# Decoder layer with linear attention, feed-forward, softmax cross-attention and routed experts

A Trainium2 kernel in raw Bass, and a series of changes to it. Each change is traced through the code, then its result is given.

The kernel runs one decoder layer over 16 blocks of 128 tokens, with one program per engine inside `nc.Block()` and named semaphores as the only order between engines. In cross-attention the tensor, scalar and vector engines each loop over 64 units: `scores`, an exponential into the four-slot ring `EXPS`, and `times_v`, while row maxima are prepared `LEAD` = 12 units ahead and transposed through bank 7 of `ps`. Groups of four finished blocks are normalised into `X2`, a view of `KVS`, and each of their tokens is given one of eight expert numbers. `ranks` counts positions by matmul into bank 7, `place` reads them, and Pool scatters the rows to DRAM with indirect DMAs. The expert slots then run in dynamic loops, with weights loaded under `ld_exp`.

## The inputs

The reference program's inputs, by name, type and shape:

~~~text
x: float32 [16, 128, 128]
ctx_1024: float32 [16, 128, 128]
L0_attn_gamma1: float32 [128]
L0_attn_beta1: float32 [128]
L0_attn_wq: float32 [128, 16, 8]
L0_attn_wk: float32 [128, 16, 8]
L0_attn_wv: float32 [128, 16, 8]
L0_attn_wo: float32 [16, 8, 128]
L0_attn_w1: float32 [128, 512]
L0_attn_b1: float32 [512]
L0_attn_w2: float32 [512, 128]
L0_attn_b2: float32 [128]
L0_xattn_q_w: float32 [128, 128]
L0_xattn_q_b: float32 [128]
L0_xattn_kv_w: float32 [256, 128]
L0_xattn_kv_b: float32 [256]
L0_xattn_qn_w: float32 [8]
L0_xattn_qn_b: float32 [8]
L0_xattn_kn_w: float32 [8]
L0_xattn_kn_b: float32 [8]
L0_xattn_out_w: float32 [128, 128]
L0_xattn_out_b: float32 [128]
L0_ffn_W1: float32 [8, 128, 512]
L0_ffn_b1: float32 [8, 512]
L0_ffn_W2: float32 [8, 512, 128]
L0_ffn_b2: float32 [8, 128]
~~~

## The kernel

This version passes the check below. Parts that the changes do not touch are left out, as marked.

~~~python
from contextlib import ExitStack
import numpy as np
import concourse.bass as bass
from concourse import mybir
F32 = mybir.dt.float32
BF16 = mybir.dt.bfloat16
I32 = mybir.dt.int32
U32 = mybir.dt.uint32
ALU = mybir.AluOpType
ACT = mybir.ActivationFunctionType
AX = mybir.AxisListType
P = 128
B = 16
H = 16
HD = 8
GB = 4
G = B // GB
W = GB * P
NTOK = B * P
NF = 4
NE = 8
SLOTS = B + NE - 1
BLOCK = 3
REGION = NTOK + BLOCK * P
BLOCKS = NTOK // (BLOCK * P) + NE
ROW = P + 4
STAB = 0.001
LN_EXP = "natural_log_exp_and_others"
NO_TOKEN = 65536.0
TERMS_K = (0, 0, 0, 1, 1, 2)
TERMS_Q = (0, 1, 2, 0, 1, 0)
KROWS = HD * len(TERMS_K)
LEAD = 12
RING = 4
TILE = 32
PAIR = 3 * (HD + 1)
HALF = 64
CONSTS = ("ident", "center", "mean8", "same_head", "rotate", "cos", "sin", "lower", "ones", "row0")
XS_SEMS = 5
SMALL = 224
def block_sem(n):
    return n * XS_SEMS // BLOCKS
# ... lines 43 to 69 left out
def decoder_layer(nc, x, ctx_in, attn_w, w1, w2, col_params, row_params, xw, eW1, eb1, eW2, eb2, consts, ones_row,
                  out):
    packed_scr = [nc.dram_tensor(f"{n}_packed_scratch", (2, HD, len(TERMS_K), HD, NTOK), BF16).ap() for n in "kq"]
    sorted_scr = nc.dram_tensor("sorted_scratch", (NE * REGION, ROW), F32).ap()
    out_rows = out.rearrange("b s e -> (b s) e")
    with ExitStack() as ctx:
        def sb(name, shape, dt=F32):
            return ctx.enter_context(nc.sbuf_tensor(name, shape, dt))
        def sem(name):
            return ctx.enter_context(nc.semaphore(name))
        X = sb("X", [P, NTOK])
        N = sb("N", [P, NTOK])
        LNT = sb("LNT", [P, NTOK])
        QP = sb("QP", [P, NTOK])
        KP = sb("KP", [P, NTOK])
        V = sb("V", [P, NTOK])
        ADD = sb("ADD", [P, NTOK])
        CTX = sb("CTX", [P, NTOK])
        KVS = sb("KVS", [P, B, P + H])
        PART = sb("PART", [P, 2, 3, W], BF16)
        QPK = sb("QPK", [P, H // 2, NTOK], BF16)
        KPK = sb("KPK", [P, H // 2, NTOK], BF16)
# ... lines 92 to 95 left out
        KN = ew1_f[:, 0:NTOK]
        KQ = ew1_f[:, NTOK:2 * NTOK]
        KS = ew2_f[:, 0:NTOK]
        VA = [sb("VA", [P, B // 2 * H // 2 * PAIR + TILE]), ew2_f[:, NTOK:NTOK + B // 2 * H // 2 * PAIR + TILE]]
        VAUG = [t[:, 0:B // 2 * H // 2 * PAIR].rearrange("p (b i d) -> p b i d", b=B // 2, i=H // 2) for t in VA]
        OT = V[:, 0:W].rearrange("p (r w) -> p r w", r=2)
        EXPS = CTX[:, :].rearrange("p (r w) -> p r w", r=4)
        qpk_f = QPK[:, :, :].rearrange("p i t -> p (i t)").bitcast(F32)
        kpk_f = KPK[:, :, :].rearrange("p i t -> p (i t)").bitcast(F32)
        CTXT = qpk_f[:, 4096:6144]
        HT = [qpk_f.rearrange("p (c w) -> p c w", c=NF)[:, :, NTOK // 8:NTOK // 8 + W],
              KVS[:, :, :].rearrange("p b e -> p (b e)")[:, 0:NF * W].rearrange("p (c w) -> p c w", c=NF)]
        X2 = KVS[:, :, 0:ROW]
        XS = kpk_f[:, 0:BLOCK * BLOCKS * ROW].rearrange("p (s r) -> p s r", r=ROW)
        XST = qpk_f[:, 0:BLOCK * BLOCKS * P]
        HE = kpk_f[:, BLOCK * BLOCKS * ROW:BLOCK * BLOCKS * ROW + 2 * NF * P].rearrange("p (c t) -> p c t", c=2 * NF)
        C = sb("C", [P, len(CONSTS) * P + SMALL])
        K = {n: C[:, i * P:(i + 1) * P] for i, n in enumerate(CONSTS)}
# ... lines 114 to 119 left out
        WA = sb("WA", [P, 4, P])
        WQ, WK, WV, WO = (WA[:, n, :] for n in range(4))
        W1 = sb("W1", [P, NF * P])
        W2 = sb("W2", [P, NF, P])
        XW = sb("XW", [P, 4, P])
        XWT = sb("XWT", [P, 4, P])
        cols = sb("cols", [P, 18])
        GAMMA, BETA, QB, KB, QNW, QNB, KNW, KNB = (cols[:, i:i + 1] for i in range(8))
        QBC, KBC = cols[:, 16:17], cols[:, 17:18]
# ... lines 129 to 137 left out
        RD = sb("RD", [P, B, H])
        M = sb("M", [P, RING, H])
        NEGM = sb("NEGM", [H, RING, P], BF16)
# ... lines 141 to 143 left out
        OH = sb("OH", [P, B, NE])
        CUM = sb("CUM", [P, B + 1, NE])
# ... lines 146 to 156 left out
        XBS = ADD[:, 0:P]
        RES = ADD[:, P:3 * P].rearrange("p (a e) -> p a e", a=2)
        OUTN = ADD[:, 3 * P:4 * P]
# ... lines 160 to 163 left out
        ps = ctx.enter_context(nc.psum_tensor("ps", [P, 8, W], F32))
        def cs(g):
            return slice(g * W, (g + 1) * W)
        def blk(t, b):
            return t[:, b * P:(b + 1) * P]
        def rows_of(t, g):
            return t[:, cs(g)].rearrange("p (b e) -> p b e", b=GB)
        def bank_rows(bank):
            return ps[:, bank, :].rearrange("p (b e) -> p b e", b=GB)
        def head_bank(t, g):
            return ((1, 1, 2, 3)[g] if t else (6 if g < G - 1 else 0))
        def var_bank(t, g):
            return (0, 0, 4, 5)[g] if t else (7 if g < G - 1 else 1)
        def x1_bank(g):
            return (0, 0, 4, 5)[g]
        def rot_bank(g):
            return (1, 6, 4, 6)[g]
        SQ = (KQ, QP); RS = (KS, KP); NORMED = (KN, V)
# ... lines 182 to 188 left out
        ld_small = sem("ld_small")
        ld_exp = sem("ld_exp")
        ld_ones = sem("ld_ones")
        s_mv = [sem(f"s_mv{n}") for n in range(3)]
# ... lines 193 to 220 left out
        s_scr = [[sem(f"s_scr_{n}{i}") for i in range(2)] for n in "kq"]
        s_pack = [[sem(f"s_pack_k{g}") for g in range(G)], [sem(f"s_pack_q{g}") for g in range(G)]]
        s_qc = sem("s_qc"); s_rot = sem("s_rot"); s_t1 = sem("s_t1"); s_t2 = sem("s_t2"); s_qh = sem("s_qh")
        s_sm = sem("s_sm"); s_max = sem("s_max")
        s_mT = sem("s_mT"); s_negm = sem("s_negm")
        s_mrow = [sem(f"s_mrow{n}") for n in range(RING)]
        s_sc = sem("s_sc"); s_exp = sem("s_exp"); s_pv = sem("s_pv")
        s_otc = sem("s_otc"); s_otT = sem("s_otT")
        s_rd2 = sem("s_rd2"); s_on = sem("s_on")
        s_oT = sem("s_oT"); s_oTs = sem("s_oTs"); s_pr = sem("s_pr"); s_y2 = sem("s_y2"); s_x2 = sem("s_x2")
        s_x2id = sem("s_x2id")
        s_rt = sem("s_rt"); s_rt_pool = sem("s_rt_pool")
        s_oh = sem("s_oh"); s_rank = sem("s_rank")
        s_ranked = sem("s_ranked"); s_pos = sem("s_pos"); s_free = sem("s_free"); s_cnt = sem("s_cnt")
        s_fillm = sem("s_fillm"); s_sort = sem("s_sort"); s_pad = sem("s_pad"); s_rows = sem("s_rows"); s_xs = [sem(f"s_xs{n}") for n in range(XS_SEMS)]
        s_xsT = sem("s_xsT"); s_xst = sem("s_xst")
        s_eb2 = sem("s_eb2")
        s_h = sem("s_h"); s_ha = sem("s_ha"); s_hb = sem("s_hb"); s_ye = sem("s_ye")
        s_xb = sem("s_xb"); s_res = sem("s_res"); s_est = sem("s_est"); s_emv = sem("s_emv")
        s_elv = sem("s_elv"); s_ers = sem("s_ers"); s_outn = sem("s_outn")
        s_next = sem("s_next"); s_out = sem("s_out")
        def registers(values, engine, low, high):
            return nc.values_load_multi_w_load_instructions(
                values, engines=[engine], min_val=low, max_val=high)[1]
        def first_slots(engine):
            return registers(cnti[0:1, 1, :], engine, 0, SLOTS)
        def places(engine):
            return registers(shifti[0:1, :], engine, 0, BLOCK * BLOCKS - SLOTS)
        block = ctx.enter_context(nc.Block())
        @block.sync
        def _(sp):
# ... lines 252 to 266 left out
            def write_parts(t, g):
                for n in range(3):
                    sp.wait_ge((s_hi, s_mid, s_lo)[n][t], g + 1)
                    for m in [m for m, part in enumerate((TERMS_K, TERMS_Q)[t]) if part == n]:
                        sp.dma_start(packed_scr[t][:, :, m, :, cs(g)].rearrange("r d i s -> (r d) i s"), PART[:, g % 2, n, :]).then_inc(s_scr[t][g % 2], 16)
            def read_packed(t, g):
                sp.wait_ge(s_scr[t][g % 2], 16 * len(TERMS_K) * (g // 2 + 1))
                if t == 1 and g == 1:
                    sp.wait_ge(s_f2, 3)
                for r in range(2):
                    sp.dma_start((KPK, QPK)[t][HALF * r:HALF * r + KROWS, :, cs(g)],
                                 packed_scr[t][r].rearrange("d m i s -> (d m) i s")[:, :, cs(g)]).then_inc(s_pack[t][g], 16)
# ... lines 279 to 284 left out
            sp.wait_ge(s_kc, G)
            sp.wait_ge(s_v2, G)
            sp.dma_start(EB1[:, :, :], eb1).then_inc(ld_exp, 16)
            sp.dma_start(EW1[:, :, :], eW1.rearrange("e d f -> d e f")).then_inc(ld_exp, 16)
            for g in range(G):
                write_parts(1, g)
                read_packed(1, g)
            sp.wait_ge(s_f2, G)
            eW2_rows = eW2.rearrange("e (c p) d -> p e c d", p=P)
            sp.dma_start(EW2[:, 0:NE // 2, :, :], eW2_rows[:, 0:NE // 2]).then_inc(ld_exp, 16)
            sp.wait_ge(s_pv, 4 * B)
            sp.dma_start(EW2[:, NE // 2:NE, :, :], eW2_rows[:, NE // 2:NE]).then_inc(ld_exp, 16)
            sp.wait_ge(s_fillm, 2)
            sp.wait_ge(s_free, 1)
            free = registers(cnti[0:1, 0, 0:NE], mybir.EngineType.SP, 0, (NE - 1) * REGION + NTOK)
            for h in range(NE):
                sp.dma_start(sorted_scr[bass.ds(free[h], BLOCK * P), :].rearrange("(s p) r -> p s r", p=P),
                             fill[:, None, :].to_broadcast([P, BLOCK, ROW])).then_inc(s_pad, 16)
            sp.wait_ge(s_rows, 1)
            row = registers(rowi[0:1, :], mybir.EngineType.SP, 0, NE * REGION - BLOCK * P)
            sp.wait_ge(s_sort, 16 * B)
            sp.wait_ge(s_pad, 16 * NE)
            sp.wait_ge(s_sc, 4 * B)
            for n in range(BLOCKS):
                sp.dma_start(XS[:, BLOCK * n:BLOCK * (n + 1), :],
                             sorted_scr[bass.ds(row[n], BLOCK * P), :].rearrange("(s p) r -> p s r", p=P)).then_inc(s_xs[block_sem(n)], 16)
        @block.tensor
        def _(pe):
            mm = nc.tensor.matmul
            def transposes(bank, src, g, done, k=GB):
                for j in range(k):
                    last = nc.tensor.transpose(ps[:, bank, j * P:(j + 1) * P], blk(src, g * GB + j), K["ident"])
                last.then_inc(done, 1)
            def keep_clock(n):
                for _ in range(n):
                    mm(ps[:, 7, 0:P], K["ident"], K["ident"], start=True, stop=True)
            pe.wait_ge(ld_mats, 16)
            def rows_to_features(n, g):
                pe.wait_ge(s_norm[n], g + 1)
                if g >= 2:
                    pe.wait_ge(s_lnT[n], g - 1)
                transposes(g % 2, N, g, s_nT[n])
            def qkv(g):
# ... lines 328 to 336 left out
                for i in range(2):
                    for j in range(GB):
                        last = mm(ps[:, 4 + 2 * (g % 2) + i, j * P:(j + 1) * P],
                                  blk(LNT, g * GB + j), (WK, WV)[i], start=True, stop=True)
                    last.then_inc(s_kv, 1)
            for g in range(G + 1):
# ... lines 343 to 359 left out
            def keys(g):
# ... lines 361 to 365 left out
                for j in range(GB):
                    last = mm(ps[:, var_bank(0, g), j * P:(j + 1) * P], blk(CTXT, g * GB + j), XWT[:, 2, :],
                              start=True, stop=True)
                last.then_inc(s_v2, 1)
            def variances(t, g):
                pe.wait_ge(s_sq[t], g + 1)
                if t == 0:
                    pe.wait_ge(s_vaug, g + 1)
                mm(ps[:, var_bank(t, g), :], K["mean8"], SQ[t][:, cs(g)], start=True, stop=True).then_inc(s_var[t], 1)
            pe.wait_ge(ld_const, 16)
            for g in range(G):
# ... lines 377 to 383 left out
                for j in range(GB):
                    b = g * GB + j
                    mm(ps[:, g % 2, j * P:(j + 1) * P], blk(KP, b), blk(V, b), start=True, stop=True)
                    last = mm(ps[:, 2 + g % 2, j:j + 1], blk(KP, b), K["ones"][:, 0:1], start=True, stop=True)
                last.then_inc(s_kvs, 1)
                if g == 0:
# ... lines 390 to 394 left out
            for g in range(G):
# ... lines 396 to 398 left out
                for j in range(GB):
                    b = g * GB + j
                    last = mm(ps[:, 4 + j // 2, (j % 2) * 2 * P:(j % 2) * 2 * P + P + H],
                              blk(QP, b), KVS[:, b, 0:P + H], start=True, stop=True)
                last.then_inc(s_num, 1)
                if g == 0:
# ... lines 405 to 439 left out
            def x1_T(g):
                pe.wait_ge(s_norm[2], g + 1)
                if g >= 2:
                    pe.wait_ge(s_g1, NF * G)
                transposes(x1_bank(g), N, g, s_nT[2])
            def queries(g):
                pe.wait_ge(s_lnT[2], g + 1)
                if g >= 2:
                    pe.wait_ge(s_g2, g + 1)
                mm(ps[:, head_bank(1, g), :], XWT[:, 0, :], LNT[:, cs(g)], start=True, stop=True).then_inc(s_qc, 1)
# ... lines 450 to 497 left out
            def unit(u):
                b, r = divmod(u, 4)
                return b, r % 2, r // 2
            def max_unit(u):
                b, r = divmod(u, 4)
                return b, 1 - r % 2, r // 2
# ... lines 504 to 527 left out
            def max_T(b):
                pe.wait_ge(s_max, 4 * (b + 1))
                if b >= 1:
                    pe.wait_ge(s_negm, b)
                nc.tensor.transpose(ps[0:H, 7, 0:P], M[:, b % RING, :], K["ident"]).then_inc(s_mT, 1)
            def scores(u, m):
# ... lines 534 to 546 left out
                for j in range(4):
                    last = mm(ps[:, 2 + u % 2, j * P:(j + 1) * P], KPK[HALF * par:HALF * par + KROWS + 1, 4 * half + j, t],
                              QPK[HALF * par:HALF * par + KROWS + 1, 4 * half + j, t], start=True, stop=True)
                    if j == 3:
                        last.then_inc(s_sc, 1)
                    if m < 4 * B:
                        score_for_max(m, j)
            def times_v(u):
                b, par, half = unit(u)
                pe.wait_ge(s_exp, u + 1)
                if u % 4 == 0 and b >= 2:
                    pe.wait_ge(s_otc, b - 1)
                if u == 0:
                    pe.wait_ge(s_lv[1], G)
                if u == 4:
                    pe.wait_ge(s_t2, G)
                if u == 0:
                    pe.wait_ge(s_vaug, G)
                for j in range(4):
                    c = (b % 8 * 8 + 4 * half + j) * PAIR + par * (HD + 1)
                    last = mm(ps[TILE * j:TILE * (j + 1), 5 + b % 2, half * P:(half + 1) * P], VA[b // 8][:, c:c + TILE],
                              EXPS[:, u % 4, j * P:(j + 1) * P], start=(par == 0), stop=(par == 1))
                last.then_inc(s_pv, 1)
            def results_T(b):
                pe.wait_ge(s_otc, b + 1)
                if b == 0:
                    pe.wait_ge(s_t2, 3)
                if b >= 1:
                    pe.wait_ge(s_on, b)
                if b >= GB and b % GB == 0:
                    pe.wait_ge(s_oTs, b // GB)
                if b > GB and b % GB == 1:
                    pe.wait_ge(s_y, G + b // GB)
                for j in range(2):
                    last = nc.tensor.transpose(ps[:, 4, j * P:(j + 1) * P], OT[:, b % 2, j * P:(j + 1) * P], K["ident"])
                last.then_inc(s_otT, 1)
            def rows_T(g):
                pe.wait_ge(s_on, GB * (g + 1))
                transposes(4, KP, g, s_oT)
            def ranks(g):
                pe.wait_ge(s_oh, g + 1)
                b = slice(g * GB, (g + 1) * GB)
                o = ps[:, 7, 0:GB * NE]
                mm(o, K["lower"], OH[:, b, :].rearrange("p b e -> p (b e)"), start=True, stop=False)
                last = mm(o, K["ones"], CUM[:, b, :].rearrange("p b e -> p (b e)"), start=False, stop=True)
                if g == G - 1:
                    last = mm(ps[:, 7, GB * NE:(GB + 1) * NE], K["ones"], CUM[:, B, :], start=True, stop=True)
                last.then_inc(s_rank, 1)
            def project(g):
                pe.wait_ge(s_oTs, g + 1)
                pe.wait_ge(s_on, min(GB * (g + 1) + 1, B))
                for j in range(GB):
                    last = mm(ps[:, 4, j * P:(j + 1) * P], blk(QP, g * GB + j), XWT[:, 3, :], start=True, stop=True)
                last.then_inc(s_pr, 1)
            pe.wait_ge(s_g1, NF * G)
            x1_T(2)
            keep_clock(6)
            queries(2)
            scores_for_max(0)
            keep_clock(4)
            scores_for_max(2)
            keep_clock(3)
            x1_T(3)
            variances(1, 2)
            scores_for_max(4)
            keep_clock(2)
            queries(3)
            scores_for_max(6)
            keep_clock(3)
            max_T(0)
            variances(1, 3)
            scores_for_max(8)
            pe.wait_ge(s_negm, 1)
            keep_clock(3)
            max_T(1)
            scores_for_max(10)
            pe.wait_ge(s_negm, 2)
            keep_clock(4)
            rotate(2)
            for u in range(4 * B):
                b, r = divmod(u, 4)
                scores(u, u + LEAD)
                if u >= 2:
                    times_v(u - 2)
                if u == 1:
                    rotate(3)
                if r == 0 and b >= 2:
                    results_T(b - 2)
                if r == 1 and b + 2 < B:
                    if b > 2 * GB and b % GB == 2:
                        pe.wait_ge(s_ranked, b // GB - 1)
                    max_T(b + 2)
                if r == 2 and b > GB and b % GB == 1:
                    rows_T(b // GB - 1)
                if r == 2 and b > GB and b % GB == 2:
                    project(b // GB - 1)
                if r == 3 and b > 2 * GB and b % GB == 1:
                    pe.wait_ge(s_negm, min(b + 3, B))
                    ranks(b // GB - 2)
            times_v(4 * B - 2)
            times_v(4 * B - 1)
            results_T(B - 2)
            results_T(B - 1)
            rows_T(G - 1)
            project(G - 1)
            pe.wait_ge(s_negm, B)
            ranks(G - 2)
            pe.wait_ge(s_ranked, G - 1)
            ranks(G - 1)
            pe.wait_ge(s_cnt, 1)
            reg = first_slots(mybir.EngineType.PE)
            shift = places(mybir.EngineType.PE)
            pe.wait_ge(s_max, 4 * B)
            pe.wait_ge(s_sort, 16 * B)
            keep_clock(10)
            for n in range(BLOCKS):
                if n == 0 or block_sem(n) != block_sem(n - 1):
# ... lines 664 to 671 left out
            pe.wait_ge(s_on, B)
            pe.wait_ge(ld_exp, 16 * 4)
            for h in range(NE):
                with pe.Fori(reg[h], reg[h + 1]) as t:
# ... lines 676 to 682 left out
                    for c in range(2 * NF):
                        e = (h + c // NF) % NE
                        if c % 2 == 0:
                            pe.wait_ge(s_ha if c < NF else s_hb, t * 2 + c % NF // 2 + 1)
                        last = mm(ps[:, 4, 0:P], HE[:, c, :], EW2[:, e, c % NF, :], start=(c == 0), stop=(c == 2 * NF - 1))
                    last.then_inc(s_ye, 1)
        @block.scalar
        def _(act):
            A = nc.scalar.activation
# ... lines 692 to 700 left out
            def affine_T(n, g):
                act.wait_ge(s_nT[n], g + 1)
                A(LNT[:, cs(g)], ps[:, g % 2, :], ACT.Identity, bias=BETA, scale=GAMMA).then_inc(s_lnT[n], 1)
            def square(t, g, done_mm, bias):
                act.wait_ge(done_mm, g + 1)
                if t == 1:
                    A(V[:, cs(g)], ps[:, head_bank(t, g), :], ACT.Identity, bias=bias)
                A(SQ[t][:, cs(g)], ps[:, head_bank(t, g), :], ACT.Square, bias=bias).then_inc(s_sq[t], 1)
# ... lines 709 to 713 left out
            def high_part(t, g):
                act.wait_ge((s_aff[0], s_qh)[t], g + 1)
                if g >= 2:
                    act.wait_ge(s_scr[t][g % 2], 16 * len(TERMS_K) * (g // 2))
                if t == 1 and g < 2:
                    act.wait_ge(s_scr[0][g % 2], 16 * len(TERMS_K) * (G // 2))
                nc.scalar.copy(PART[:, g % 2, 0, :], (KN, ADD)[t][:, cs(g)]).then_inc(s_hi[t], 1)
            def middle_part(t, g):
                act.wait_ge(s_r1[t], g + 1)
                nc.scalar.copy(PART[:, g % 2, 1, :], (KQ, KP)[t][:, cs(g)]).then_inc(s_mid[t], 1)
            def parts(t, g):
                high_part(t, g)
                middle_part(t, g)
            def copy_x1T(g):
                act.wait_ge(s_nT[2], g + 1)
                nc.scalar.copy(LNT[:, cs(g)], ps[:, x1_bank(g), :]).then_inc(s_lnT[2], 1)
            act.wait_ge(ld_small, 16)
            def copy_v(g):
                act.wait_ge(s_kv, 2 * g + 2)
                nc.scalar.copy(V[:, cs(g)], ps[:, 5 + 2 * (g % 2), :]).then_inc(s_v, 1)
# ... lines 734 to 765 left out
            for g in range(G + 1):
# ... lines 767 to 773 left out
                if g < G:
                    for c in range(NF):
                        act.wait_ge(s_f1, NF * g + c + 1)
                        if g >= 2 and c == 0:
                            act.wait_ge(s_f2, g - 1)
                        A(HT[g % 2][:, c, :], ps[:, 4 + c, :], ACT.Gelu, bias=B1C[:, c:c + 1]).then_inc(s_g1, 1)
# ... lines 780 to 797 left out
            def negate_max(b):
                act.wait_ge(s_mT, b + 1)
                if b >= RING:
                    act.wait_ge(s_mrow[b % RING], 16 * (b // RING))
                A(NEGM[:, b % RING, :], ps[0:H, 7, 0:P], ACT.Copy, scale=-1.0).then_inc(s_negm, 1)
                act.wait_ge(s_negm, b + 1)
                act.dma_start(QPK[KROWS:HALF + KROWS + 1:HALF, :, b * P:(b + 1) * P],
                              NEGM[:, b % RING, :]).then_inc(s_mrow[b % RING], 16)
# ... lines 806 to 816 left out
            def copy_oT(g):
                act.wait_ge(s_oT, g + 1)
                nc.scalar.copy(QP[:, cs(g)], ps[:, 4, :]).then_inc(s_oTs, 1)
            def copy_results(b):
                act.wait_ge(s_pv, 4 * (b + 1))
# ... lines 822 to 826 left out
            def inv_std_x2(g):
                act.wait_ge(s_y2, g + 1)
                b = slice(g * GB, (g + 1) * GB)
                A(lnv[:, 3, b], mv[:, 3, b, 1], ACT.Ln, bias=1e-5).then_inc(s_elv, 1)
                act.wait_ge(s_elv, g + 1)
                A(rstd[:, 3, b], lnv[:, 3, b], ACT.Exp, scale=-0.5).then_inc(s_ers, 1)
            for u in range(4 * B):
                b, r = divmod(u, 4)
                act.wait_ge(s_sc, u + 1)
                if u >= 4:
                    act.wait_ge(s_pv, u - 3)
                A(EXPS[:, u % 4, :], ps[:, 2 + u % 2, :], ACT.Exp).then_inc(s_exp, 1)
                if u == 0:
                    high_part(1, 2)
                if u == 2:
                    middle_part(1, 2)
                if u == 4:
                    high_part(1, 3)
                if u == 7:
                    middle_part(1, 3)
                if r == 1 and b + 2 < B:
                    negate_max(b + 2)
                if r == 2 and b >= 1:
                    copy_results(b - 1)
                if r == 3 and b > GB and b % GB == 1:
                    copy_oT(b // GB - 1)
                if r == 2 and b > GB and b % GB == 3:
                    inv_std_x2(b // GB - 1)
            copy_results(B - 1)
            copy_oT(G - 1)
            inv_std_x2(G - 1)
            act.wait_ge(s_cnt, 1)
            nc.scalar.preload_act_table_set(LN_EXP)
            reg = first_slots(mybir.EngineType.Activation)
            for n in range(BLOCKS):
                act.wait_ge(s_xsT, n + 1)
                nc.scalar.copy(XST[:, BLOCK * n * P:BLOCK * (n + 1) * P], ps[:, n % 2, 0:BLOCK * P]).then_inc(s_xst, 1)
            act.wait_ge(ld_exp, 16 * 4)
            def slot_inv_std(t):
                act.wait_ge(s_emv, t + 1)
                A(emv[:, 2:3], emv[:, 1:2], ACT.Ln, bias=1e-5).then_inc(s_elv, 1)
                act.wait_ge(s_elv, t + G + 1)
                A(emv[:, 3:4], emv[:, 2:3], ACT.Exp, scale=-0.5).then_inc(s_ers, 1)
            for h in range(NE):
                with act.Fori(reg[h], reg[h + 1]) as t:
                    for k in range(2):
                        act.wait_ge(s_h, t * 4 + k + 1)
# ... lines 874 to 880 left out
        def _(dve):
            ts, tt, stt = nc.vector.tensor_scalar, nc.vector.tensor_tensor, nc.vector.scalar_tensor_tensor
            n_st = [0]
            def mean_var(src, n, g, done):
                for j in range(GB):
                    b = g * GB + j
                    nc.vector.bn_stats(st[:, b, :], src(b)).then_inc(s_st, 1)
                    n_st[0] += 1
                for j in range(GB):
                    b = g * GB + j
                    dve.wait_ge(s_st, n_st[0] - GB + 1 + j)
                    last = nc.vector.bn_aggr(mv[:, n, b, :], st[:, b, :])
                last.then_inc(done, 1)
            def normalise(dst, src, n, g, ready, done):
                dve.wait_ge(ready, g + 1)
                for j in range(GB):
                    b = g * GB + j
                    last = ts(dst(b), src(b), mv[:, n, b, 0:1], rstd[:, n, b:b + 1], ALU.subtract, ALU.mult)
                last.then_inc(done, 1)
            for g in range(G + 1):
                if g < G:
                    dve.wait_ge(ld_x[g], 16)
                    mean_var(lambda b: blk(X, b), 0, g, s_mv[0])
                if g >= 1:
                    normalise(lambda b: blk(N, b), lambda b: blk(X, b), 0, g - 1, s_rstd[0], s_norm[0])
            for g in range(G):
                dve.wait_ge(s_q, g + 1)
# ... lines 908 to 910 left out
            def head_norm(t, g, bias):
                dve.wait_ge(s_rs[t], g + 1)
                if t == 0:
                    stt(out=KN[:, cs(g)], in0=ps[:, head_bank(t, g), :], scalar=bias, in1=KS[:, cs(g)],
                        op0=ALU.add, op1=ALU.mult).then_inc(s_n8[t], 1)
                else:
                    tt(V[:, cs(g)], V[:, cs(g)], KP[:, cs(g)], ALU.mult).then_inc(s_n8[t], 1)
            def values(g):
# ... lines 919 to 940 left out
            for g in range(G):
# ... lines 942 to 948 left out
                for j in range(GB):
                    b = g * GB + j
                    dve.wait_ge(s_rd1, 2 * g + j // 2 + 1)
                    o = ps[:, 4 + j // 2, (j % 2) * 2 * P:(j % 2) * 2 * P + P]
                    last = tt(blk(KP, b).rearrange("p (h d) -> p h d", d=HD), o.rearrange("p (h d) -> p h d", d=HD),
                              RD[:, b, :][:, :, None].to_broadcast([P, H, HD]), ALU.mult)
                last.then_inc(s_att, 1)
            head_norm(0, 1, KBC)
            for g in range(G):
# ... lines 958 to 961 left out
                dve.wait_ge(s_add, g + 1)
                mean_var(lambda b: blk(ADD, b), 1, g, s_mv[1])
            for g in range(G):
                normalise(lambda b: blk(N, b), lambda b: blk(ADD, b), 1, g, s_rstd[1], s_norm[1])
            head_norm(0, 2, KBC)
            values(3)
            head_norm(0, 3, KBC)
            def first_sum(g):
# ... lines 970 to 972 left out
                dve.wait_ge(s_y, g + 1)
                mean_var(lambda b: blk(LNT, b), 2, g, s_mv[2])
            def normalise_x1(g):
                normalise(lambda b: blk(N, b), lambda b: blk(LNT, b), 2, g, s_rstd[2], s_norm[2])
            def times_sin(g):
                dve.wait_ge(s_rot, g + 1)
                tt(QP[:, cs(g)].rearrange("p (b s) -> p b s", b=GB), bank_rows(rot_bank(g)),
                   K["sin"][:, None, :].to_broadcast([P, GB, P]), ALU.mult).then_inc(s_t2, 1)
# ... lines 981 to 997 left out
            def maxima(u):
                b, r = divmod(u, 4)
                par, half = 1 - r % 2, r // 2
                dve.wait_ge(s_sm, u + 1)
                if r == 0 and b >= RING:
                    dve.wait_ge(s_mT, b - RING + 1)
                c = par * 8 + half * 4
                nc.vector.tensor_reduce(M[:, b % RING, c:c + 4], bank_rows(u % 2), AX.X, ALU.max).then_inc(s_max, 1)
            def attention_rows(b):
                dve.wait_ge(s_otT, b + 1)
                o = ps[:, 4, 0:2 * P].rearrange("p (i x) -> p i x", x=TILE)[:, :, 0:2 * (HD + 1)].rearrange("p (f j) (a d) -> p f j a d", f=2, a=2)
                nc.vector.reciprocal(RD[:, b, :].rearrange("p (f j a) -> p f j a", f=2, j=4), o[:, :, :, :, HD]).then_inc(s_rd2, 1)
                dve.wait_ge(s_rd2, b + 1)
                tt(blk(KP, b).rearrange("p (j f a d) -> p f j a d", j=4, f=2, a=2), o[:, :, :, :, 0:HD],
                   RD[:, b, :].rearrange("p (f j a) -> p f j a", f=2, j=4)[:, :, :, :, None].to_broadcast([P, 2, 4, 2, HD]), ALU.mult).then_inc(s_on, 1)
            def add_x1(g):
                dve.wait_ge(s_pr, g + 1)
                dve.wait_ge(s_x1b, g + 1)
                tt(N[:, cs(g)], ps[:, 4, :], X[:, cs(g)], ALU.add).then_inc(s_y, 1)
                dve.wait_ge(s_y, G + g + 1)
            def normalise_x2(g):
                normalise(lambda b: X2[:, b, 0:P], lambda b: blk(N, b), 3, g, s_ers, s_x2)
            steps = [0]
            def step(ins):
                steps[0] += 1
                ins.then_inc(s_rt, 1)
                dve.wait_ge(s_rt, steps[0])
            def whole_parts(g):
                bs = slice(g * GB, (g + 1) * GB)
                dve.wait_ge(s_x2, g + 1)
                SUM, MAG, NEAR, UP = (rt[:, i, bs] for i in range(4))
                step(tt(SUM, X2[:, bs, 0], X2[:, bs, 1], ALU.add))
                step(stt(out=MAG, in0=SUM, scalar=-1.0, in1=SUM, op0=ALU.mult, op1=ALU.max))
                step(nc.vector.tensor_copy(rti[:, 0, bs], MAG))
                step(nc.vector.tensor_copy(NEAR, rti[:, 0, bs]))
                step(tt(UP, NEAR, MAG, ALU.is_gt))
                step(tt(NEAR, NEAR, UP, ALU.subtract))
            def experts(g):
                bs = slice(g * GB, (g + 1) * GB)
                SUM, NEAR, NEG, HH = (rt[:, i, bs] for i in (0, 2, 4, 5))
                whole, mod = rti[:, 0, bs], rti[:, 1, bs]
                step(ts(NEG, SUM, 0.0, -2.0, ALU.is_lt, ALU.mult))
                step(stt(out=HH, in0=NEG, scalar=1.0, in1=NEAR, op0=ALU.add, op1=ALU.mult))
                step(ts(HH, HH, 32.0, None, ALU.add))
                step(nc.vector.tensor_copy(whole, HH))
                step(ts(mod, whole, NE - 1, None, ALU.bitwise_and))
                step(nc.vector.tensor_copy(HH, mod))
                step(tt(OH[:, bs, :], HH[:, :, None].to_broadcast([P, GB, NE]), expert_no[:, None, :].to_broadcast([P, GB, NE]),
                        ALU.is_equal))
            def count_experts(g):
                dve.wait_ge(s_oh, g)
                for b in range(g * GB, (g + 1) * GB - 1):
                    step(tt(CUM[:, b + 1, :], CUM[:, b, :], OH[:, b, :], ALU.add))
                b = (g + 1) * GB - 1
                tt(CUM[:, b + 1, :], CUM[:, b, :], OH[:, b, :], ALU.add).then_inc(s_oh, 1)
                dve.wait_ge(s_oh, g + 1)
            def place(g):
                bs = slice(g * GB, (g + 1) * GB)
                HH = rt[:, 6, bs]
                dve.wait_ge(s_rank, g + 1)
                if g >= 1:
                    dve.wait_ge(s_pos, g)
                tt(rank[:, :, :], ps[:, 7, 0:GB * NE].rearrange("p (b e) -> p b e", e=NE), OH[:, bs, :],
                   ALU.mult).then_inc(s_ranked, 1)
                dve.wait_ge(s_ranked, g + 1)
                step(nc.vector.tensor_reduce(HH, rank[:, :, :], AX.X, ALU.add))
                nc.vector.tensor_copy(posu[:, bs], HH).then_inc(s_pos, 1)
# ... lines 1065 to 1073 left out
            for u in range(4 * B):
# ... lines 1075 to 1078 left out
                    times_sin(3)
                if u == 3:
                    add_rotation(3)
                if r == 1 and b >= 2:
                    attention_rows(b - 2)
                if r == 3 and b > GB and b % GB == 2:
                    add_x1(b // GB - 1)
                if r == 0 and b > GB and b % GB == 3:
                    mean_var(lambda b: blk(N, b), 3, b // GB - 1, s_y2)
                if r == 0 and b > 2 * GB and b % GB == 2:
                    place(b // GB - 2)
            attention_rows(B - 2)
            attention_rows(B - 1)
            add_x1(G - 1)
            mean_var(lambda b: blk(N, b), 3, G - 1, s_y2)
            place(G - 2)
            normalise_x2(G - 1)
            whole_parts(G - 1)
            experts(G - 1)
            count_experts(G - 1)
            place(G - 1)
            free = ps[:, 7, GB * NE:(GB + 1) * NE]
            nc.vector.tensor_copy(cnti[:, 0, 0:NE], free).then_inc(s_free, 1)
# ... lines 1102 to 1115 left out
                    first[:, 1, 1:NE][:, None, :].to_broadcast([P, BLOCKS, NE - 1]), ALU.is_ge))
            step(tt(later[:, :, :], later[:, :, :], skip[:, None, :].to_broadcast([P, BLOCKS, NE - 1]), ALU.mult))
            step(nc.vector.tensor_reduce(blk_row[:, 0, :], later[:, :, :], AX.X, ALU.add))
            step(stt(out=blk_row[:, 0, :], in0=block_no, scalar=float(BLOCK * P), in1=blk_row[:, 0, :], op0=ALU.mult, op1=ALU.add))
            step(stt(out=blk_row[:, 1, :], in0=block_no, scalar=first[:, 1, NE:NE + 1], in1=blk_row[:, 0, :], op0=ALU.is_lt, op1=ALU.mult))
            nc.vector.tensor_copy(rowi[:, :], blk_row[:, 1, :]).then_inc(s_rows, 1)
            step(stt(out=cnt[:, 0, 0, :], in0=first[:, 1, 0:NE], scalar=float(BLOCK), in1=first[:, 0, 0:NE], op0=ALU.mult, op1=ALU.subtract))
            nc.vector.tensor_copy(shifti[:, :], cnt[:, 0, 0, :])
            nc.vector.tensor_copy(cnti[:, 1, :], first[:, 0, :]).then_inc(s_cnt, 1)
            dve.wait_ge(ld_exp, 16 * 4)
            dve.wait_ge(s_cnt, 1)
            nc.vector.memset(RES[:, 0, :], 0.0).then_inc(s_res, 1)
            nc.vector.memset(emv[:, :], 0.0).then_inc(s_emv, 1)
            reg = first_slots(mybir.EngineType.DVE)
            def slot_norm(t):
                dve.wait_ge(s_ers, t + G + 1)
                dve.wait_ge(s_out, t * 16 + 16)
                dve.wait_ge(s_next, t + 1)
                nc.vector.tensor_copy(tok_u[:, :], tok_next[:, :])
# ... lines 1135 to 1154 left out
        def _(pool):
# ... lines 1156 to 1171 left out
            def key_parts(g):
                pool.wait_ge(s_n8[0], g + 1)
                ts(KN[:, cs(g)], KN[:, cs(g)], KNW, KNB, ALU.mult, ALU.add).then_inc(s_aff[0], 1)
                low(0, g, KN, KQ)
# ... lines 1176 to 1182 left out
            def x1_plus_bias(g):
                pool.wait_ge(s_norm[2], g + 1)
                tt(rows_of(X, g), rows_of(N, g), rows[:, 2, :][:, None, :].to_broadcast([P, GB, P]), ALU.add).then_inc(s_x1b, 1)
# ... lines 1186 to 1204 left out
            pool.wait_ge(s_f2, G)
            nc.gpsimd.tensor_copy(X2[:, :, P:ROW], token_no[:, :, None].to_broadcast([P, B, ROW - P])).then_inc(s_x2id, 1)
            pool.wait_ge(s_qc, G)
            pool.dma_start(EB2, eb2[None, :, :].to_broadcast([P, NE, P])).then_inc(s_out, 16)
# ... lines 1209 to 1214 left out
            def pool_step(ins):
                pool_steps[0] += 1
                ins.then_inc(s_rt_pool, 1)
                pool.wait_ge(s_rt_pool, pool_steps[0])
            def normalise_rows(g):
                pool.wait_ge(s_ers, g + 1)
                for j in range(GB):
                    b = g * GB + j
                    last = ts(X2[:, b, 0:P], blk(N, b), mv[:, 3, b, 0:1], rstd[:, 3, b:b + 1], ALU.subtract, ALU.mult)
                last.then_inc(s_x2, 1)
            def route(g):
                bs = slice(g * GB, (g + 1) * GB)
                SUM, MAG, NEAR, UP, SIGN, HH = (rt[:, i, bs] for i in range(6))
                whole = rti[:, 0, bs]
                pool.wait_ge(s_x2, g + 1)
                pool_step(tt(SUM, X2[:, bs, 0], X2[:, bs, 1], ALU.add))
                pool_step(ts(SIGN, SUM, 0.0, 2.0, ALU.is_ge, ALU.mult))
                pool_step(ts(SIGN, SIGN, -1.0, 1.0, ALU.add, ALU.mult))
                pool_step(tt(MAG, SUM, SIGN, ALU.mult))
                pool_step(nc.gpsimd.tensor_copy(whole, MAG))
                pool_step(nc.gpsimd.tensor_copy(NEAR, whole))
                pool_step(tt(UP, NEAR, MAG, ALU.subtract))
                pool_step(ts(UP, UP, 0.0, 1.0, ALU.is_gt, ALU.mult))
                pool_step(tt(NEAR, NEAR, UP, ALU.subtract))
                pool_step(tt(HH, NEAR, SIGN, ALU.mult))
                pool_step(ts(MAG, HH, 1.0 / NE, 4.0, ALU.mult, ALU.add))
                pool_step(nc.gpsimd.tensor_copy(whole, MAG))
                pool_step(nc.gpsimd.tensor_copy(NEAR, whole))
                pool_step(tt(MAG, MAG, NEAR, ALU.subtract))
                pool_step(ts(UP, MAG, 0.0, float(NE), ALU.is_lt, ALU.mult))
                pool_step(ts(MAG, MAG, float(NE), 1.0, ALU.mult, ALU.mult))
                pool_step(tt(HH, MAG, UP, ALU.add))
                pool_step(tt(OH[:, bs, :], HH[:, :, None].to_broadcast([P, GB, NE]), expert_no[:, None, :].to_broadcast([P, GB, NE]),
                             ALU.subtract))
                pool_step(ts(OH[:, bs, :], OH[:, bs, :], 0.0, 1.0, ALU.is_equal, ALU.mult))
                if g == 0:
                    pool_step(nc.gpsimd.tensor_copy(CUM[:, 0, :], region))
                for b in range(g * GB, (g + 1) * GB - 1):
                    pool_step(tt(CUM[:, b + 1, :], CUM[:, b, :], OH[:, b, :], ALU.add))
                b = (g + 1) * GB - 1
                tt(CUM[:, b + 1, :], CUM[:, b, :], OH[:, b, :], ALU.add).then_inc(s_oh, 1)
                pool.wait_ge(s_oh, g + 1)
            def scatter(g):
                pool.wait_ge(s_pos, g + 1)
                pool.wait_ge(s_x2, g + 1)
                for b in range(g * GB, (g + 1) * GB):
                    if g < 2:
                        pool.wait_ge(s_sc, 16 * g + 41 + 2 * (b % GB))
                    pool.indirect_dma_start(sorted_scr, bass.IndirectOffsetOnAxis(ap=posu[:, b:b + 1], axis=0),
                                            X2[:, b, :], None).then_inc(s_sort, 16)
            normalise_rows(0)
            route(0)
            scatter(0)
            normalise_rows(1)
            route(1)
            scatter(1)
            normalise_rows(2)
            route(2)
            scatter(2)
            scatter(3)
            pool.wait_ge(s_cnt, 1)
            pool.wait_ge(s_eb2, 2)
            last_row = pool.to_reg(NTOK - 1)
            reg = first_slots(mybir.EngineType.Pool)
            shift = places(mybir.EngineType.Pool)
            nc.gpsimd.memset(tok_next[:, :], int(NO_TOKEN)).then_inc(s_next, 1)
            pool.wait_ge(s_xsT, BLOCKS)
# ... lines 1282 to 1295 left out
def kernel(**inputs):
# ... lines 1297 to 1303 left out
    def give(name, v):
        arrays[name] = v = _np.ascontiguousarray(v)
        args.append(nc.dram_tensor(name, v.shape, _mybir.dt.from_np(v.dtype), kind="ExternalInput").ap())
    def per_unit(v):
        return _np.moveaxis(v.reshape(v.shape[:-1] + (NF, P)), -1, 0)
    def per_head(v):
        return _np.tile(_np.repeat(v, 8), 2)
# ... lines 1311 to 1322 left out
    kv_w = a["L0_xattn_kv_w"]
    place = _np.arange(H)
    head = 8 * (place % 4 // 2) + 2 * (place // 4) + place % 2
    out_w = a["L0_xattn_out_w"].reshape(P, H, HD)[:, head].reshape(P, P)
    give("in_xw_dram", _np.stack([a["L0_xattn_q_w"], kv_w[:P], kv_w[P:], out_w]))
# ... lines 1328 to 1333 left out
    args.append(nc.dram_tensor("out_0_dram", (B, P, P), F32, kind="ExternalOutput").ap())
# ... lines 1335 to 1338 left out
~~~

## The check

Each version is built for the chip and then run in the instruction-level simulator with its race detector on. The run must end, and the outputs must be finite and agree with the reference within bounds. A version can fail by a data race (a PSUM bank conflict among them), a semaphore race, a deadlock, NaN or inf, wrong values, a read of memory that it has not written, or a refusal by the build. The simulator fills memory that was never written with NaN and refuses most reads of bytes that still belong to an earlier tile.

## Change 1, to the kernel above

~~~diff
--- before.py
+++ after.py
@@ -635,6 +635,8 @@
                 if r == 1 and b + 2 < B:
                     if b > 2 * GB and b % GB == 2:
                         pe.wait_ge(s_ranked, b // GB - 1)
+                    pe.wait_ge(s_negm, b + 2)
+                    keep_clock(2)
                     max_T(b + 2)
                 if r == 2 and b > GB and b % GB == 1:
                     rows_T(b // GB - 1)
@@ -840,9 +842,9 @@
                     high_part(1, 2)
                 if u == 2:
                     middle_part(1, 2)
-                if u == 4:
+                if u == 3:
                     high_part(1, 3)
-                if u == 7:
+                if u == 6:
                     middle_part(1, 3)
                 if r == 1 and b + 2 < B:
                     negate_max(b + 2)
@@ -861,7 +863,7 @@
             for n in range(BLOCKS):
                 act.wait_ge(s_xsT, n + 1)
                 nc.scalar.copy(XST[:, BLOCK * n * P:BLOCK * (n + 1) * P], ps[:, n % 2, 0:BLOCK * P]).then_inc(s_xst, 1)
-            act.wait_ge(ld_exp, 16 * 4)
+            act.wait_ge(ld_exp, 16 * 3)
             def slot_inv_std(t):
                 act.wait_ge(s_emv, t + 1)
                 A(emv[:, 2:3], emv[:, 1:2], ACT.Ln, bias=1e-5).then_inc(s_elv, 1)
~~~

The change adds a wait on `s_negm` and `keep_clock(2)` before each in-loop `max_T`, runs the scalar engine's `high_part(1, 3)` and `middle_part(1, 3)` one unit earlier, and lowers its `ld_exp` wait to 48. Two things are to be checked: whether bank 7 of `ps` holds nothing still unread when `keep_clock` writes it, and whether every load the scalar engine depends on is complete before use.

`keep_clock` writes `ps[:, 7, 0:P]`, and in the loop `max_T` and `ranks` write bank 7 too. The maxima of block b + 1 are read by `negate_max(b + 1)`, whose activation raises `s_negm` to b + 2, the count that `pe.wait_ge(s_negm, b + 2)` asks. `ranks(0)` is issued at b = 9, r = 3. The next `keep_clock`, at b = 10, stands behind `pe.wait_ge(s_ranked, b // GB - 1)`, a wait for 1, raised by the instruction of `place(0)` that reads the bank. `ranks(1)`, at b = 13, r = 3, follows the last in-loop `max_T`. Nothing unread is overwritten. `max_T(b + 2)` already asks that `s_negm` count itself, so the added wait needs nothing new.

`ld_exp` receives 16 each from `EB1`, `EW1` and two halves of `EW2`. `EW2` is read by the tensor engine after `pe.wait_ge(ld_exp, 16 * 4)`. The scalar slot loop opens with `act.wait_ge(s_h, t * 4 + k + 1)`, and the matmul results it consumes come from the `pe.Fori` loop behind that full count of 64. The moved `high_part` and `middle_part` carry their own waits with them. `high_part(1, 3)` follows unit 3's exponential, and the vector engine's `add_rotation(3)` stands in its unit 3, so no exponential of units 0 to 3 is held back by the earlier wait.

Verdict: it passes the check.

Result: the version passed the check.

## Change 2, to the kernel above

~~~diff
--- before.py
+++ after.py
@@ -291,9 +291,9 @@
                 read_packed(1, g)
             sp.wait_ge(s_f2, G)
             eW2_rows = eW2.rearrange("e (c p) d -> p e c d", p=P)
-            sp.dma_start(EW2[:, 0:NE // 2, :, :], eW2_rows[:, 0:NE // 2]).then_inc(ld_exp, 16)
             sp.wait_ge(s_pv, 4 * B)
-            sp.dma_start(EW2[:, NE // 2:NE, :, :], eW2_rows[:, NE // 2:NE]).then_inc(ld_exp, 16)
+            for h in (0, NE // 2):
+                sp.dma_start(EW2[:, h:h + NE // 2, :, :], eW2_rows[:, h:h + NE // 2]).then_inc(ld_exp, 16)
             sp.wait_ge(s_fillm, 2)
             sp.wait_ge(s_free, 1)
             free = registers(cnti[0:1, 0, 0:NE], mybir.EngineType.SP, 0, (NE - 1) * REGION + NTOK)
@@ -633,23 +633,26 @@
                 if r == 0 and b >= 2:
                     results_T(b - 2)
                 if r == 1 and b + 2 < B:
-                    if b > 2 * GB and b % GB == 2:
-                        pe.wait_ge(s_ranked, b // GB - 1)
+                    if b == 2 * GB + 3:
+                        pe.wait_ge(s_ranked, 1)
                     max_T(b + 2)
                 if r == 2 and b > GB and b % GB == 1:
                     rows_T(b // GB - 1)
                 if r == 2 and b > GB and b % GB == 2:
                     project(b // GB - 1)
-                if r == 3 and b > 2 * GB and b % GB == 1:
-                    pe.wait_ge(s_negm, min(b + 3, B))
-                    ranks(b // GB - 2)
+                if u == 4 * (2 * GB + 2) + 2:
+                    pe.wait_ge(s_negm, b + 3)
+                    ranks(0)
+                if u == 4 * (3 * GB + 3) + 2:
+                    pe.wait_ge(s_negm, B)
+                    ranks(1)
             times_v(4 * B - 2)
             times_v(4 * B - 1)
             results_T(B - 2)
             results_T(B - 1)
             rows_T(G - 1)
             project(G - 1)
-            pe.wait_ge(s_negm, B)
+            pe.wait_ge(s_ranked, G - 2)
             ranks(G - 2)
             pe.wait_ge(s_ranked, G - 1)
             ranks(G - 1)
@@ -1085,10 +1088,16 @@
                     add_x1(b // GB - 1)
                 if r == 0 and b > GB and b % GB == 3:
                     mean_var(lambda b: blk(N, b), 3, b // GB - 1, s_y2)
-                if r == 0 and b > 2 * GB and b % GB == 2:
-                    place(b // GB - 2)
+                if u == 4 * (3 * GB + 3) + 3:
+                    normalise_x2(2)
+                if u == 4 * (2 * GB + 3):
+                    place(0)
+            place(1)
+            whole_parts(2)
             attention_rows(B - 2)
             attention_rows(B - 1)
+            experts(2)
+            count_experts(2)
             add_x1(G - 1)
             mean_var(lambda b: blk(N, b), 3, G - 1, s_y2)
             place(G - 2)
@@ -1258,8 +1267,8 @@
                 pool.wait_ge(s_pos, g + 1)
                 pool.wait_ge(s_x2, g + 1)
                 for b in range(g * GB, (g + 1) * GB):
-                    if g < 2:
-                        pool.wait_ge(s_sc, 16 * g + 41 + 2 * (b % GB))
+                    if g == 0:
+                        pool.wait_ge(s_sc, 46 + 2 * b)
                     pool.indirect_dma_start(sorted_scr, bass.IndirectOffsetOnAxis(ap=posu[:, b:b + 1], axis=0),
                                             X2[:, b, :], None).then_inc(s_sort, 16)
             normalise_rows(0)
@@ -1268,8 +1277,6 @@
             normalise_rows(1)
             route(1)
             scatter(1)
-            normalise_rows(2)
-            route(2)
             scatter(2)
             scatter(3)
             pool.wait_ge(s_cnt, 1)
~~~

The change issues both `EW2` loads after the `s_pv` wait, moves group 2's normalisation and routing from Pool to the vector engine, and reschedules `ranks`, `place` and scatter waits. Two things are to be checked: whether each `s_x2` wait can be met only by the groups it stands for, and whether bank 7 of `ps` keeps each `ranks` result until `place` reads it.

Two engines increment `s_x2`. Pool's `normalise_rows(0)` and `normalise_rows(1)` add two, and the vector engine's `normalise_x2(2)` and `normalise_x2(3)` add two more. Pool's `route(1)` asks for 2 in `pool.wait_ge(s_x2, g + 1)`. The vector engine issues `normalise_x2(2)` at u = 63 behind `s_ers` >= 3, which the scalar engine raises without any signal from Pool's `normalise_rows(1)` or `route(1)`. Through `place(0)` at u = 44 it follows `route(0)`. `place(1)`, which follows `route(1)` through `ranks(1)` and `s_oh`, comes only after the loop.

So with the count at 1, group 2's increment can make it 2 and release `route(1)` while `normalise_rows(1)` is unfinished. The wait does not stand for groups 0 and 1 alone.

Bank 7 is kept. `ranks(0)` at u = 42 follows `s_negm` >= 13, and `max_T(13)` waits for `s_ranked` >= 1. `ranks(1)` follows the last `max_T`; `ranks(2)` and `ranks(3)` wait for `s_ranked` 2 and 3. The fault is the shared count.

Verdict: it fails with a semaphore race.

Result: the version failed with a semaphore race.

~~~text
SemaphoreRace: DVE (I-4272) increments semaphore 218:s_x2 from 2 to 3 and is not ordered after Pool (I-5048)'s wait for it >= 2, which can be met by Pool (I-5046) (incremented it to 2) and also by this update: on hardware the wait may pass after either.
~~~

## Change 3, to the kernel above

~~~diff
--- before.py
+++ after.py
@@ -227,7 +227,7 @@
         s_sc = sem("s_sc"); s_exp = sem("s_exp"); s_pv = sem("s_pv")
         s_otc = sem("s_otc"); s_otT = sem("s_otT")
         s_rd2 = sem("s_rd2"); s_on = sem("s_on")
-        s_oT = sem("s_oT"); s_oTs = sem("s_oTs"); s_pr = sem("s_pr"); s_y2 = sem("s_y2"); s_x2 = sem("s_x2")
+        s_oT = sem("s_oT"); s_oTs = sem("s_oTs"); s_pr = sem("s_pr"); s_y2 = sem("s_y2"); s_x2 = sem("s_x2"); s_x2v = sem("s_x2v")
         s_x2id = sem("s_x2id")
         s_rt = sem("s_rt"); s_rt_pool = sem("s_rt_pool")
         s_oh = sem("s_oh"); s_rank = sem("s_rank")
@@ -633,23 +633,26 @@
                 if r == 0 and b >= 2:
                     results_T(b - 2)
                 if r == 1 and b + 2 < B:
-                    if b > 2 * GB and b % GB == 2:
-                        pe.wait_ge(s_ranked, b // GB - 1)
+                    if b == 2 * GB + 3:
+                        pe.wait_ge(s_ranked, 1)
                     max_T(b + 2)
                 if r == 2 and b > GB and b % GB == 1:
                     rows_T(b // GB - 1)
                 if r == 2 and b > GB and b % GB == 2:
                     project(b // GB - 1)
-                if r == 3 and b > 2 * GB and b % GB == 1:
-                    pe.wait_ge(s_negm, min(b + 3, B))
-                    ranks(b // GB - 2)
+                if u == 4 * (2 * GB + 2) + 2:
+                    pe.wait_ge(s_negm, b + 3)
+                    ranks(0)
+                if u == 4 * (3 * GB + 3) + 2:
+                    pe.wait_ge(s_negm, B)
+                    ranks(1)
             times_v(4 * B - 2)
             times_v(4 * B - 1)
             results_T(B - 2)
             results_T(B - 1)
             rows_T(G - 1)
             project(G - 1)
-            pe.wait_ge(s_negm, B)
+            pe.wait_ge(s_ranked, G - 2)
             ranks(G - 2)
             pe.wait_ge(s_ranked, G - 1)
             ranks(G - 1)
@@ -1016,7 +1019,7 @@
                 tt(N[:, cs(g)], ps[:, 4, :], X[:, cs(g)], ALU.add).then_inc(s_y, 1)
                 dve.wait_ge(s_y, G + g + 1)
             def normalise_x2(g):
-                normalise(lambda b: X2[:, b, 0:P], lambda b: blk(N, b), 3, g, s_ers, s_x2)
+                normalise(lambda b: X2[:, b, 0:P], lambda b: blk(N, b), 3, g, s_ers, s_x2v)
             steps = [0]
             def step(ins):
                 steps[0] += 1
@@ -1024,7 +1027,7 @@
                 dve.wait_ge(s_rt, steps[0])
             def whole_parts(g):
                 bs = slice(g * GB, (g + 1) * GB)
-                dve.wait_ge(s_x2, g + 1)
+                dve.wait_ge(s_x2v, g - 1)
                 SUM, MAG, NEAR, UP = (rt[:, i, bs] for i in range(4))
                 step(tt(SUM, X2[:, bs, 0], X2[:, bs, 1], ALU.add))
                 step(stt(out=MAG, in0=SUM, scalar=-1.0, in1=SUM, op0=ALU.mult, op1=ALU.max))
@@ -1085,10 +1088,16 @@
                     add_x1(b // GB - 1)
                 if r == 0 and b > GB and b % GB == 3:
                     mean_var(lambda b: blk(N, b), 3, b // GB - 1, s_y2)
-                if r == 0 and b > 2 * GB and b % GB == 2:
-                    place(b // GB - 2)
+                if u == 4 * (3 * GB + 3) + 3:
+                    normalise_x2(2)
+                if u == 4 * (2 * GB + 3):
+                    place(0)
+            place(1)
+            whole_parts(2)
             attention_rows(B - 2)
             attention_rows(B - 1)
+            experts(2)
+            count_experts(2)
             add_x1(G - 1)
             mean_var(lambda b: blk(N, b), 3, G - 1, s_y2)
             place(G - 2)
@@ -1256,10 +1265,10 @@
                 pool.wait_ge(s_oh, g + 1)
             def scatter(g):
                 pool.wait_ge(s_pos, g + 1)
-                pool.wait_ge(s_x2, g + 1)
+                pool.wait_ge(s_x2 if g < 2 else s_x2v, g % 2 + 1)
                 for b in range(g * GB, (g + 1) * GB):
-                    if g < 2:
-                        pool.wait_ge(s_sc, 16 * g + 41 + 2 * (b % GB))
+                    if g == 0:
+                        pool.wait_ge(s_sc, 46 + 2 * b)
                     pool.indirect_dma_start(sorted_scr, bass.IndirectOffsetOnAxis(ap=posu[:, b:b + 1], axis=0),
                                             X2[:, b, :], None).then_inc(s_sort, 16)
             normalise_rows(0)
@@ -1268,8 +1277,6 @@
             normalise_rows(1)
             route(1)
             scatter(1)
-            normalise_rows(2)
-            route(2)
             scatter(2)
             scatter(3)
             pool.wait_ge(s_cnt, 1)
~~~

The change moves group 2's normalisation and routing from Pool to the vector engine, gives that engine's `X2` writes their own semaphore `s_x2v`, and reschedules `ranks`, `place` and scatter waits. Two things are to be checked: whether every `s_x2` and `s_x2v` wait covers the `X2` group read after it, and whether bank 7 of `ps` keeps each `ranks` result until `place` reads it.

Pool alone raises `s_x2`, to 2, through `normalise_rows(0)` and `normalise_rows(1)`; `route` and `scatter` of groups 0 and 1 ask 1 and 2. The vector engine alone raises `s_x2v`, to 2, through `normalise_x2(2)` and `normalise_x2(3)`. `dve.wait_ge(s_x2v, g - 1)` asks 1 and 2 for those groups, and `pool.wait_ge(s_x2 if g < 2 else s_x2v, g % 2 + 1)` asks the same. Each count names exactly the groups read after it.

`ranks(0)` at u = 42 follows `s_negm` >= 13, so `negate_max(12)` has read bank 7. The next writer, `max_T(13)` at u = 45, waits for `s_ranked` >= 1, raised by `place(0)`'s read. `ranks(1)` at u = 62 follows `s_negm` >= 16, past all maxima. `ranks(2)` and `ranks(3)` wait for `s_ranked` 2 and 3.

`ranks(1)` needs `s_oh` 2 from `route(1)`, which Pool reaches after `scatter(0)`. That scatter's largest `s_sc` wait is 52, met by `scores` at u = 51, so no circle forms.

Verdict: it passes the check.

Result: the version passed the check.

## Change 4, to the kernel above

~~~diff
--- before.py
+++ after.py
@@ -1085,6 +1085,8 @@
                     add_x1(b // GB - 1)
                 if r == 0 and b > GB and b % GB == 3:
                     mean_var(lambda b: blk(N, b), 3, b // GB - 1, s_y2)
+                if r == 3 and b > GB and b % GB == 3:
+                    normalise_x2(b // GB - 1)
                 if r == 0 and b > 2 * GB and b % GB == 2:
                     place(b // GB - 2)
             attention_rows(B - 2)
@@ -1122,7 +1124,7 @@
             step(stt(out=cnt[:, 0, 0, :], in0=first[:, 1, 0:NE], scalar=float(BLOCK), in1=first[:, 0, 0:NE], op0=ALU.mult, op1=ALU.subtract))
             nc.vector.tensor_copy(shifti[:, :], cnt[:, 0, 0, :])
             nc.vector.tensor_copy(cnti[:, 1, :], first[:, 0, :]).then_inc(s_cnt, 1)
-            dve.wait_ge(ld_exp, 16 * 4)
+            dve.wait_ge(ld_exp, 16 * 3)
             dve.wait_ge(s_cnt, 1)
             nc.vector.memset(RES[:, 0, :], 0.0).then_inc(s_res, 1)
             nc.vector.memset(emv[:, :], 0.0).then_inc(s_emv, 1)
~~~

The change adds `normalise_x2` calls for groups 0 to 2 to the vector engine's attention loop and lowers that engine's `ld_exp` wait from 64 to 48. Two things are to be checked: whether each `X2` group and its `s_x2` increment have one writer ordered against every other access, and whether every load the vector engine depends on is complete before use.

The vector loop now calls `normalise_x2` at r = 3 of b = 7, 11 and 15, for groups 0, 1 and 2. It writes `X2[:, b, 0:P]`, part of `KVS`, behind `dve.wait_ge(ready, g + 1)` on `s_ers`. Pool still calls `normalise_rows` for the same three groups, writing the same `X2[:, b, 0:P]` behind `pool.wait_ge(s_ers, g + 1)`. For group 0 both wait for `s_ers` >= 1, raised by the scalar engine's `inv_std_x2(0)`. Neither waits for the other, so the two writes of block 0 are unordered: a data race on `KVS`.

`s_x2` also gets seven increments for four groups, so two writes of group 0 can satisfy `route(1)`'s wait for 2. That second fault is met later, since Pool's first `s_x2` wait, in `route(0)`, follows the racing write.

For the loads, the last one issued on `ld_exp` is the second half of `EW2`, read by the tensor engine behind its own `pe.wait_ge(ld_exp, 16 * 4)`. The memsets of `RES` and `emv` after the lowered wait read no loaded data.

Verdict: it fails with a data race.

Result: the version failed with a data race.

~~~text
RaceCondition: Single-core race (core 0)
WRITE(KVS) without proper synchronization with prior op WRITE(KVS) which is DVE instruction #306, but this WRITE is only synchronized with DVE instructions through #300.
Prior Instruction I-4154 : DVE TensorScalarPtr wait:S[s_ers]>=1 out=[dt.float32@KVS_set:[[2304, 128], [1, 128]]] in=[dt.float32@N_set:[[2048, 128], [1, 128]], dt.float32@mv_set+96:[[128, 128], [1, 1]], dt.float32@rstd_set+48:[[64, 128], [1, 1]]] op0=AluOpType.subtract reverse0=False op1=AluOpType.mult reverse1=False apply_transpose=False is_tensor_scalar_addr=False is_scalar_tensor_tensor=False is_tensor_tensor_scan=False negate_second_output=False 
[cut]
~~~

## Change 5, on top of change 3

~~~diff
--- before.py
+++ after.py
@@ -291,9 +291,9 @@
                 read_packed(1, g)
             sp.wait_ge(s_f2, G)
             eW2_rows = eW2.rearrange("e (c p) d -> p e c d", p=P)
-            sp.dma_start(EW2[:, 0:NE // 2, :, :], eW2_rows[:, 0:NE // 2]).then_inc(ld_exp, 16)
             sp.wait_ge(s_pv, 4 * B)
-            sp.dma_start(EW2[:, NE // 2:NE, :, :], eW2_rows[:, NE // 2:NE]).then_inc(ld_exp, 16)
+            for h in (0, NE // 2):
+                sp.dma_start(EW2[:, h:h + NE // 2, :, :], eW2_rows[:, h:h + NE // 2]).then_inc(ld_exp, 16)
             sp.wait_ge(s_fillm, 2)
             sp.wait_ge(s_free, 1)
             free = registers(cnti[0:1, 0, 0:NE], mybir.EngineType.SP, 0, (NE - 1) * REGION + NTOK)
~~~

The change issues the first-half `EW2` load after the `s_pv` wait, next to the second-half load, instead of before it. Two things are to be checked: whether all earlier contents of the memory under `EW2`, `KS` and `VA[1]` included, are finished with when the loads write it, and whether every reader of `EW2` waits on `ld_exp` for both halves.

`EW2` has 8 × 4 × 128 = 4096 floats per partition, 2048 in each half. `KS` is `ew2_f[:, 0:NTOK]`, the first half; `VA[1]` begins at `NTOK`, in the second. The last read of `KS` is `head_norm(0, 3, KBC)`, ahead of the vector engine's attention loop. `results_T(13)` waits for `s_on` >= 13, raised by later instructions of that strict FIFO queue, and precedes `times_v(62)` and `times_v(63)`, which bring `s_pv` to 64. `times_v` reads `VA[1]` for b = 8 to 15, and 64 counts every unit. `sp.wait_ge(s_pv, 4 * B)` stands before both loads, so both regions are finished with.

`for h in (0, NE // 2):` covers experts 0 to 3 and 4 to 7, adding 16 each. With `EB1` and `EW1` the total is 64. `EW2[:, e, c % NF, :]` is read after `pe.wait_ge(ld_exp, 16 * 4)`, which only four complete loads can reach. The three engines' `ld_exp` waits come after their attention loops, so nothing that raises `s_pv` needs the postponed load.

Verdict: it passes the check.

Result: the version passed the check.
